# A change to a kernel

A Trainium2 kernel in raw Bass. Each change is traced through the code before it is run; then its result is given, and at the end why.

## The inputs

From the reference program:

~~~python
kernel_name = 'mk_xattn_ffn_d1_seqx_r2_c2380f'
_drawn_inputs = setup_inputs
def setup_inputs(seed: int=0):
    np.random.seed(seed)
    _w = jnp.asarray
    def _rec_inputs():
        import jax
        import jax.numpy as jnp
        _rk = jax.random.key(seed)
        x = -0.0003929 + 0.9999 * jax.random.normal(jax.random.fold_in(_rk, 1), (8, 512, 2048), jnp.float32)
        _lenS = 512 - jax.random.randint(jax.random.fold_in(_rk, 7), (8,), 0, max(1, 512 // 4) + 1, jnp.int32)
        _lenS2 = 512 - jax.random.randint(jax.random.fold_in(_rk, 8), (8,), 0, max(1, 512 // 4) + 1, jnp.int32)
        _ctx_4096P = jax.random.normal(jax.random.fold_in(_rk, 11), (8, 16, 2048), jnp.float32)
        _ctx_4096c = jax.random.dirichlet(jax.random.fold_in(_rk, 511), 0.3 * jnp.ones((16,), jnp.float32), (8, 512))
        _ctx_4096t = jnp.einsum('bsk,bkd->bsd', _ctx_4096c, _ctx_4096P)
        _ctx_4096t = _ctx_4096t * jax.lax.rsqrt(jnp.mean(jnp.square(_ctx_4096t)) + 1e-12) * 0.953939
        ctx_4096 = 2.81802e-05 + 1.00001 * (_ctx_4096t + 0.3 * jax.random.normal(jax.random.fold_in(_rk, 611), (8, 512, 2048), jnp.float32))
        return (x, ctx_4096)
    x, ctx_4096 = _rec_inputs()
    def _L0_xattn_setup():
        import jax, jax.numpy as jnp
        import numpy as np
        EMB_DIM = 256
        HEADS = 8
        key = jax.random.key(seed)
        kq, kk, kv = jax.random.split(key, 3)
        B, C, N = (8, EMB_DIM, 2048)
        q = jax.random.normal(kq, (B, C, N), dtype=jnp.float32)
        k = jax.random.normal(kk, (B, C, N), dtype=jnp.float32)
        v = jax.random.normal(kv, (B, C, N), dtype=jnp.float32)
        return {'q': q, 'k': k, 'v': v}
    _L0_xattn_all = _L0_xattn_setup()
    _L0_xattn_in = {k: v for k, v in _L0_xattn_all.items() if k in ()}
    del _L0_xattn_all
    def _L0_ffn_setup():
        import jax, jax.numpy as jnp
        import numpy as np
        LORA_SCALE = 16.0 / jnp.sqrt(16.0)
        TOP_K = 2
        key = jax.random.key(seed)
        k1, k2, k3, k4 = jax.random.split(key, 4)
        B_, S, D, O, E, R = (4, 1024, 2048, 2048, 4, 16)
        x = jax.random.normal(k1, (B_, S, D), dtype=jnp.float32)
        router_w = jax.random.normal(k2, (E, D), dtype=jnp.float32) * 0.02
        A = jax.random.normal(k3, (E, R, D), dtype=jnp.float32) * 0.02
        B = jax.random.normal(k4, (O,), dtype=jnp.float32)
        B = jax.random.normal(k4, (E, O, R), dtype=jnp.float32) * 0.02
        return {'x': x, 'router_w': router_w, 'A': A, 'B': B}
    _L0_ffn_all = _L0_ffn_setup()
    _L0_ffn_in = {k: v for k, v in _L0_ffn_all.items() if k in ('router_w', 'A', 'B')}
    del _L0_ffn_all
    return {'x': x, 'ctx_4096': ctx_4096, 'L0_ffn_router_w': _L0_ffn_in['router_w'], 'L0_ffn_A': _L0_ffn_in['A'], 'L0_ffn_B': _L0_ffn_in['B']}
def setup_inputs(seed=0):
    import zlib
    import numpy as np
    out = dict(_drawn_inputs(seed))
    spreads = {}
    factors = {}
    for name, (base, spread) in spreads.items():
        noise = np.random.default_rng([zlib.crc32(name.encode()), seed]).standard_normal(out[name].shape)
        drawn = base * np.exp(spread * noise) if base else spread * noise
        out[name] = jnp.asarray(drawn.astype(out[name].dtype))
    for name, factor in factors.items():
        out[name] = (out[name] * factor).astype(out[name].dtype)
    return out
~~~

## The kernel

This version passes the check below. Parts that the changes do not touch are left out, as marked.

~~~python
from contextlib import ExitStack
import concourse.bass as bass
from concourse import mybir
P = 128
ALU = mybir.AluOpType
ACT = mybir.ActivationFunctionType
AX = mybir.AxisListType
F32 = mybir.dt.float32
F32R = mybir.dt.float32r
BF16 = mybir.dt.bfloat16
EPS = 1e-5
LORA_SCALE = 4.0
RING = 4
G = 4
CH = 4
DH = 64
class Tile:
    def __init__(self, turn, c):
        self.turn, self.c = turn, c
    def __add__(self, n):
        return Tile(self.turn, self.c + n)
    def __sub__(self, n):
        return Tile(self.turn, self.c - n)
    def count(self, per_tile, more=0):
        return self.turn * (4 * per_tile) + (self.c * per_tile + more)
    def uses(self, by=1):
        return self.turn * by + (self.c // RING) * by
    @property
    def slot(self):
        return self.c % RING
    @property
    def par(self):
        return self.c % 2
    def live(self, tiles):
        return not isinstance(self.turn, int) or 0 <= 4 * self.turn + self.c < tiles
def after(eng, sem, value):
    if not isinstance(value, int) or value > 0:
        eng.wait_ge(sem, value)
def run_slots(nc, eng, first, last, loop_first, loop_last, body):
    turns = (loop_last - loop_first + 1) // 4
    for s in range(first, loop_first):
        body(Tile(0, s))
    with eng.Fori(0, turns) as turn:
        for j in range(4):
            body(Tile(turn, loop_first + j))
    for s in range(loop_first + 4 * turns, last + 1):
        body(Tile(0, s))
def repeat(eng, times, body):
    with eng.Fori(0, times):
        body()
def xattn_lora_moe_kernel(nc, x, ctx_in, router_w, A, B, out):
    NB, C, N = x.shape
    E, R, _ = A.shape
    ER = E * R
    NT = NB * C // P
    NCH = N // P
    W = N // G
    NQ = 96
    assert NCH == G * CH and ER == 64 and ER + E <= NQ and W == 512 and P == 2 * DH
    x_rows = x.rearrange("b c n -> (b c) n")
    ctx_rows = ctx_in.rearrange("b c n -> (b c) n")
    out_rows = out.rearrange("b c n -> (b c) n")
    with ExitStack() as stack:
        def sb(name, shape, dt=F32):
            return stack.enter_context(nc.sbuf_tensor(name, shape, dt))
        def bank(name, shape=(P, 512)):
            return stack.enter_context(nc.psum_tensor(name, list(shape), F32))
        def sem(name):
            return stack.enter_context(nc.semaphore(name))
# ... lines 70 to 94 left out
        rstd2 = sb("rstd2", [P, RING])
        cen = sb("cen", [P, NQ])
        lmax = sb("lmax", [P, 1])
        lbias = sb("lbias", [P, 1])
# ... lines 99 to 103 left out
        gsum = sb("gsum", [P, 1])
        grec = sb("grec", [P, 1])
        cen_scaled = sb("cen_scaled", [P, ER])
        mid = sb("mid", [P, ER])
        mid_hl = sb("mid_hl", [P, 2, ER], F32R)
        midT = sb("midT", [P, P], F32R)
        ident = sb("ident", [P, P])
        minus_half = sb("minus_half", [P, 1])
        ones = sb("ones", [P, P])
        order_mask = sb("order_mask", [P, E, 2 * E])
        w_rows = sb("w_rows", [NQ, N])
        wT = sb("wT", [P, NCH, NQ])
        w_sums = sb("w_sums", [P, NQ])
        b_rows = sb("b_rows", [P, E, NCH, R])
        b_twice = sb("b_twice", [P, NCH, 2, E, R])
        b_hi = sb("b_hi", [P, N], F32R)
        b_lo = sb("b_lo", [P, N], F32R)
        ctxT_ps = bank("ctxT_ps")
        attn_ps = bank("attn_ps")
        x1T_ps = bank("x1T_ps")
        delta_ps = bank("delta_ps")
        kv_ps = bank("kv_ps")
        raw_ps = bank("raw_ps")
        num_ps = bank("num_ps", (P, 2, 512))
        last_delta = [delta_ps, attn_ps, ctxT_ps, kv_ps]
        spare = [x1T_ps, delta_ps, raw_ps]
        ctx_landed = [sem(f"ctx_landed{i}") for i in range(RING)]
        ctx0_landed = [sem(f"ctx0_landed{g}") for g in range(G - 1)]
        x_landed = [sem(f"x_landed{i}") for i in range(RING)]
        out_stored = [sem(f"out_stored{i}") for i in range(RING)]
        w_landed = sem("w_landed")
        r_landed = sem("r_landed")
        b_landed = [sem(f"b_landed{e}") for e in range(E)]
        ident_zeroed = sem("ident_zeroed")
        ident_made = sem("ident_made")
        pool_consts = sem("pool_consts")
        w_pad = sem("w_pad")
        wT_turned = sem("wT_turned")
        wT_copied = sem("wT_copied")
        w_summed = sem("w_summed")
        w_sums_copied = sem("w_sums_copied")
        b_twice_made = sem("b_twice_made")
        b_turned = sem("b_turned")
        b_hi_made = sem("b_hi_made")
        b_lo_made = sem("b_lo_made")
        ctxT_done = sem("ctxT_done")
        kv_done = sem("kv_done")
        num_done = sem("num_done")
        attn_done = sem("attn_done")
        x1T_done = sem("x1T_done")
        raw_done = sem("raw_done")
        midT_done = sem("midT_done")
# ... lines 156 to 194 left out
        def cols(g):
            return slice(g * W, (g + 1) * W)
        def ending(t):
            return isinstance(t.turn, int) and t.c >= NT - 2
        def delta_bank(t, g):
            return last_delta[g] if ending(t) else delta_ps
        WARM_UP = 10
        POOL_CONSTS = 8 + 2 * (E - 1)
        block = stack.enter_context(nc.Block())
        @block.sync
        def _(sp):
            def load_ctx(t):
                sp.dma_start(ctx_sb[:, t.slot, :], ctx_rows[bass.ts(t.count(1), P), :]).then_inc(ctx_landed[t.slot], 16)
            def load_x(t):
                sp.dma_start(x_sb[:, t.slot, :], x_rows[bass.ts(t.count(1), P), :]).then_inc(x_landed[t.slot], 16)
            for g in range(G):
                landed = ctx0_landed[g] if g < G - 1 else ctx_landed[0]
                sp.dma_start(ctx_sb[:, 0, cols(g)], ctx_rows[0:P, cols(g)]).then_inc(landed, 16)
            load_ctx(Tile(0, 1))
            load_x(Tile(0, 0))
            sp.dma_start(w_rows[0:ER, :], A.rearrange("e r n -> (e r) n")).then_inc(w_landed, 16)
            sp.wait_ge(w_pad, 1)
            sp.dma_start(w_rows[ER:ER + E, :], router_w).then_inc(r_landed, 16)
            load_ctx(Tile(0, 2))
            load_x(Tile(0, 1))
            for e in range(E):
                sp.dma_start(b_rows[:, e, :, :], B[e].rearrange("(p j) r -> p j r", j=NCH)).then_inc(b_landed[e], 16)
            load_ctx(Tile(0, 3))
            load_x(Tile(0, 2))
            load_x(Tile(0, 3))
            def slot(s):
                if (s - 4).live(NT):
                    t = s - 4
                    if isinstance(t.turn, int) and t.c == NT - 1:
                        for g in range(G):
                            sp.wait_ge(out_made, t.count(G, g + 1))
                            sp.dma_start(out_rows[t.c * P:(t.c + 1) * P, cols(g)],
                                         x1_sb[:, t.slot, cols(g)]).then_inc(out_stored[t.slot], 16)
                        return
                    after(sp, out_made, t.count(G, G))
                    sp.dma_start(out_rows[bass.ts(t.count(1), P), :], x1_sb[:, t.slot, :]).then_inc(out_stored[t.slot], 16)
                if (s + 4).live(NT):
                    if s.live(NT):
                        after(sp, ctxT_done, s.count(G, G))
                    load_ctx(s + 4)
                if (s + 3).live(NT) and (s - 1).live(NT):
                    after(sp, x1_made, (s - 1).count(G, G))
                    load_x(s + 3)
            run_slots(nc, sp, 0, NT + 3, 4, NT - 5, slot)
            for i in range(RING):
                sp.wait_ge(out_stored[i], 16 * (NT // RING + (G - 1 if i == Tile(0, NT - 1).slot else 0)))
        @block.gpsimd
        def _(pool):
            pool.memset(ident[:], 0.0).then_inc(ident_zeroed, 1)
            pool.wait_ge(ident_zeroed, 1)
            pool.affine_select(out=ident[:], in_=ident[:], compare_op=ALU.not_equal, fill=1.0, base=0,
                               pattern=[[-1, P]], channel_multiplier=1).then_inc(ident_made, 1)
            pool.wait_ge(ident_made, 1)
            order = order_mask
            fills = [(ones[:], 1.0), (vT[:, 0, :, P:P + 2], 1.0), (vT[:, 1, :, P:P + 2], 1.0), (kv_bd[:], 0.0),
                     (minus_half[:], -0.5), (order[:], 0.0)]
            fills += [(kv_bd[h * DH:(h + 1) * DH, :, h * (DH + 1) + DH:h * (DH + 1) + DH + 1], 1.0) for h in range(2)]
            fills += [(order[:, e, e + 1:E], 1.0) for e in range(E - 1)]
            fills += [(order[:, e, E:E + e], 1.0) for e in range(1, E)]
            assert len(fills) == POOL_CONSTS
            for n, (what, value) in enumerate(fills):
                if n >= 1:
                    pool.wait_ge(pool_consts, n)
                pool.memset(what, value).then_inc(pool_consts, 1)
            def root(t, var, rstd, ready, made):
                if t.live(NT):
                    after(pool, ready, t.count(1, 1))
                    pool.tensor_tensor(rstd[:, t.slot:t.slot + 1], var[:, t.slot:t.slot + 1], minus_half[:],
                                       ALU.pow).then_inc(made, 1)
            def slot(s):
                root(s - 3, var2e, rstd2, var2e_made, rstd2_made)
                t = s + 1
                if t.live(NT) and not (isinstance(t.turn, int) and t.c < 2):
                    after(pool, kmax_made, t.count(1, 1))
                    pool.tensor_tensor(ctx_sb[:, t.slot, :], ctx_sb[:, t.slot, :],
                                       kmax[:, t.slot:t.slot + 1].to_broadcast([P, N]),
                                       ALU.subtract).then_inc(ctx_shifted, 1)
                root(s + 1, var1e, rstd1, var1e_made, rstd1_made)
            run_slots(nc, pool, -1, NT + 2, 4, NT - 2, slot)
        @block.tensor
        def _(pe):
            pe.wait_ge(ident_made, 1)
            def turn_identity():
                for _ in range(4):
                    pe.transpose(raw_ps[:, 0:P], ident[:], ident[:])
            repeat(pe, WARM_UP, turn_identity)
            def turn_w():
                pe.wait_ge(w_landed, 16)
                pe.wait_ge(r_landed, 16)
                for g in range(G):
                    if g >= 3:
                        pe.wait_ge(wT_copied, g - 2)
                    for j in range(CH):
                        c = g * CH + j
                        mm = pe.transpose(spare[g % 3][:, j * NQ:(j + 1) * NQ], w_rows[:, c * P:(c + 1) * P],
                                          ident[0:NQ, 0:NQ])
                    mm.then_inc(wT_turned, 1)
            def sum_w():
                pe.wait_ge(pool_consts, POOL_CONSTS)
                pe.wait_ge(wT_copied, G)
                for c in range(NCH):
                    mm = pe.matmul(raw_ps[:, 0:NQ], ones[:], wT[:, c, :], start=(c == 0), stop=(c == NCH - 1))
                mm.then_inc(w_summed, 1)
            def turn_b(g):
                if g == 0:
                    pe.wait_ge(b_twice_made, 2)
                    pe.wait_ge(wT_copied, G)
                if g >= 2:
                    pe.wait_ge(b_lo_made, g - 1)
                for j in range(CH):
                    mm = pe.transpose(spare[g % 2][:, j * P:(j + 1) * P],
                                      b_twice[:, g * CH + j, :, :, :].rearrange("p d e r -> p (d e r)"), ident[:])
                mm.then_inc(b_turned, 1)
            def turn_ctx(t, g):
                if not t.live(NT):
                    return
                if isinstance(t.turn, int) and t.c == 0 and g < G - 1:
                    pe.wait_ge(ctx0_shifted, g + 1)
                elif g == 0 or isinstance(t.turn, int) and t.c == 0:
                    after(pe, ctx_shifted, t.count(1, 1))
                after(pe, kvT_made, t.count(2 * G, 2 * g))
                for j in range(CH):
                    c = g * CH + j
                    mm = pe.transpose(ctxT_ps[:, j * P:(j + 1) * P], ctx_sb[:, t.slot, c * P:(c + 1) * P], ident[:])
                mm.then_inc(ctxT_done, 1)
            def kv(t, g):
                if not t.live(NT):
                    return
                if g == 0:
                    after(pe, kv_copied, t.count(2))
                after(pe, kvT_made, t.count(2 * G, 2 * g + 2))
                for j in range(CH):
                    mm = pe.matmul(kv_ps[:, 0:P + 2], ekT[:, g % 2, j, :], vT[:, g % 2, j, :],
                                   start=(g == 0 and j == 0), stop=(g == G - 1 and j == CH - 1))
                mm.then_inc(kv_done, 1)
            def numerator(t, g):
                if not t.live(NT):
# ... lines 337 to 341 left out
                for j in range(CH):
                    c = g * CH + j
                    at = (j % 2) * 2 * (DH + 1)
                    mm = pe.matmul(num_ps[:, j // 2, at:at + 2 * (DH + 1)], q_sb[:, t.par, c * P:(c + 1) * P],
                                   kv_bd[:, t.par, :], start=True, stop=True)
                mm.then_inc(num_done, 1)
            def turn_attn(t, g):
                if not t.live(NT):
                    return
                after(pe, attnT_made, t.count(G, g + 1))
                after(pe, x1_made, t.count(G, g))
                for j in range(CH):
                    mm = pe.transpose(attn_ps[:, j * P:(j + 1) * P], attnT[:, g % 2, j, :], ident[:])
                mm.then_inc(attn_done, 1)
            def turn_x1(t, g):
                if not t.live(NT):
                    return
                after(pe, x1_made, t.count(G, g + 1))
                after(pe, x1T_copied, t.count(G, g))
                for j in range(CH):
                    c = g * CH + j
                    mm = pe.transpose(x1T_ps[:, j * P:(j + 1) * P], x1_sb[:, t.slot, c * P:(c + 1) * P], ident[:])
                mm.then_inc(x1T_done, 1)
            def project(t, g):
                if not t.live(NT):
                    return
                if g == 0:
                    after(pe, cen_made, t.count(1))
                after(pe, x1T_copied, t.count(G, g + 1))
                for j in range(CH):
                    mm = pe.matmul(raw_ps[:, 0:NQ], x1T[:, g % 2, j, :], wT[:, g * CH + j, :],
                                   start=(g == 0 and j == 0), stop=(g == G - 1 and j == CH - 1))
                mm.then_inc(raw_done, 1)
            def turn_mid(t):
                if not t.live(NT):
                    return
                after(pe, mid_lo_made, t.count(1, 1))
                after(pe, out_made, (t - 1).count(G, 1) if ending(t - 1) else t.count(G))
                pe.transpose(delta_ps[:, 0:P], mid_hl[:].rearrange("p d m -> p (d m)").bitcast(F32),
                             ident[:]).then_inc(midT_done, 1)
            def delta(t, g):
                if not t.live(NT):
                    return
                after(pe, midT_copied, t.count(1, 1))
                ps = delta_bank(t, g)
                if not ending(t):
                    after(pe, out_made, t.count(G, g))
                elif ending(t - 1):
                    pe.wait_ge(out_made, (t - 1).count(G, g + 1))
                pe.matmul(ps[:], midT[:], b_hi[:, cols(g)], start=True, stop=False)
                pe.matmul(ps[:], midT[:], b_lo[:, cols(g)], start=False, stop=True).then_inc(delta_done, 1)
            def slot(s):
                early = isinstance(s.turn, int)
                if early and s.c == 1:
                    turn_b(0)
                    turn_b(1)
                if early and s.c == 2:
                    pe.wait_ge(w_sums_copied, 1)
                    pe.wait_ge(b_lo_made, G)
                for g in range(G):
                    turn_ctx(s, g)
                    if g >= 1:
                        kv(s, g - 1)
                    turn_x1(s - 2, g)
                    if g >= 1:
                        project(s - 2, g - 1)
                        turn_attn(s - 1, g - 1)
                    if g == 2:
                        turn_mid(s - 3)
                    numerator(s - 1, g)
                    if g == 0 and not ending(s - 4):
                        delta(s - 4, G - 1)
                    if g >= 2 and not ending(s - 3):
                        delta(s - 3, g - 2)
                kv(s, G - 1)
                project(s - 2, G - 1)
                turn_attn(s - 1, G - 1)
                if ending(s - 3):
                    for g in range(G):
                        delta(s - 3, g)
                else:
                    delta(s - 3, G - 2)
                if early and s.c == 0:
                    turn_w()
                if early and s.c == 1:
                    turn_b(2)
                    turn_b(3)
                    sum_w()
            run_slots(nc, pe, 0, NT + 3, 4, NT - 1, slot)
        @block.scalar
        def _(act):
            def copy_wT():
                for g in range(G):
                    act.wait_ge(wT_turned, g + 1)
                    act.activation(wT[:, g * CH:(g + 1) * CH, :],
                                   spare[g % 3][:, 0:CH * NQ].rearrange("p (j w) -> p j w", j=CH),
                                   ACT.Copy).then_inc(wT_copied, 1)
            def copy_w_sums():
                act.wait_ge(w_summed, 1)
                act.activation(w_sums[:], raw_ps[:, 0:NQ], ACT.Copy).then_inc(w_sums_copied, 1)
            def b_high(g):
                act.wait_ge(b_turned, g + 1)
                act.activation(b_hi[:].rearrange("k (p j) -> k j p", j=NCH)[:, g * CH:(g + 1) * CH, :],
                               spare[g % 2][:].rearrange("k (j p) -> k j p", j=CH), ACT.Copy).then_inc(b_hi_made, 1)
            def transposed_ctx(t, g):
                if not t.live(NT):
                    return
                after(act, ctxT_done, t.count(G, g + 1))
                after(act, kv_done, t.count(G, g - 1))
                act.activation(vT[:, g % 2, :, 0:P], ctxT_ps[:].rearrange("p (j c) -> p j c", j=CH),
                               ACT.Copy).then_inc(kvT_made, 1)
                act.activation(ekT[:, g % 2, :, :], ctxT_ps[:].rearrange("p (j c) -> p j c", j=CH),
                               ACT.Exp).then_inc(kvT_made, 1)
            def query(t, g):
                if not t.live(NT):
                    return
                if g == 0:
                    after(act, nbias1_made, t.count(1, 1))
                after(act, num_done, (t - 2).count(G, g + 1))
                act.activation(q_sb[:, t.par, cols(g)], x_sb[:, t.slot, cols(g)], ACT.Exp,
                               bias=nbias1[:, t.slot:t.slot + 1],
                               scale=rstd1[:, t.slot:t.slot + 1]).then_inc(q_made, 1)
            def copy_x1T(t, g):
                if not t.live(NT):
                    return
                after(act, x1T_done, t.count(G, g + 1))
                after(act, raw_done, t.count(G, g - 1))
                act.activation(x1T[:, g % 2, :, :], x1T_ps[:].rearrange("p (j c) -> p j c", j=CH),
                               ACT.Copy).then_inc(x1T_copied, 1)
            def square(t, g):
                if not t.live(NT):
                    return
                if g == 0:
                    after(act, negmean2_made, t.count(1, 1))
                after(act, squares_made, t.count(G, g - 1))
                act.activation(junk[:, g % 2, :], x1_sb[:, t.slot, cols(g)], ACT.Square,
                               bias=negmean2[:, t.slot:t.slot + 1],
                               accum_out=x1_sq[:, t.slot, g:g + 1]).then_inc(squares_made, 1)
            def copy_kv(t):
                if not t.live(NT):
                    return
                after(act, rz_made, t.count(1, 1))
                after(act, num_done, (t - 1).count(G))
                for h in range(2):
                    rows = slice(h * DH, (h + 1) * DH)
                    act.activation(kv_bd[rows, t.par, h * (DH + 1):h * (DH + 1) + DH], kv_ps[rows, h * DH:(h + 1) * DH],
                                   ACT.Copy, scale=rz[rows, t.slot:t.slot + 1]).then_inc(kv_copied, 1)
            def gate_exp(t):
                if not t.live(NT):
                    return
                after(act, lbias_made, t.count(1, 1))
                act.activation(gexp[:], cen[:, ER:ER + E], ACT.Exp, bias=lbias[:, 0:1],
                               scale=rstd2[:, t.slot:t.slot + 1]).then_inc(gexp_made, 1)
            def copy_midT(t):
                if not t.live(NT):
                    return
                after(act, midT_done, t.count(1, 1))
                after(act, delta_done, t.count(G))
                act.activation(midT[:], delta_ps[:, 0:P], ACT.Copy).then_inc(midT_copied, 1)
            def slot(s):
                early = isinstance(s.turn, int)
                if early and s.c == 1:
                    b_high(0)
                    b_high(1)
                for g in range(G):
                    transposed_ctx(s, g)
                    copy_x1T(s - 2, g)
                    if g == 2:
                        copy_midT(s - 3)
                    if not (early and s.c == 0):
                        query(s, g)
                    if g == 0:
                        gate_exp(s - 3)
                    square(s - 2, g)
                    if early and s.c == 0 and g == G - 1:
                        for first_g in range(G):
                            query(s, first_g)
                        copy_wT()
                copy_kv(s)
                if early and s.c == 1:
                    b_high(2)
                    b_high(3)
                    copy_w_sums()
            act.wait_ge(pool_consts, POOL_CONSTS)
            run_slots(nc, act, 0, NT + 2, 4, NT - 1, slot)
        @block.vector
        def _(dve):
            def b_twice_parts():
                for e in range(E):
                    dve.wait_ge(b_landed[e], 16)
                for d in range(2):
                    dve.tensor_copy(b_twice[:, :, d, :, :], b_rows[:].rearrange("p e j r -> p j e r")).then_inc(b_twice_made, 1)
            def b_low(groups):
                for g in groups:
                    dve.wait_ge(b_hi_made, g + 1)
                    both = spare[g % 2]
                    hi = b_hi[:].rearrange("k (p j) -> k j p", j=NCH)[:, g * CH:(g + 1) * CH, :]
                    lo = b_lo[:].rearrange("k (p j) -> k j p", j=NCH)[:, g * CH:(g + 1) * CH, :]
                    dve.tensor_tensor(lo, both[:].rearrange("k (j p) -> k j p", j=CH), hi,
                                      ALU.subtract).then_inc(b_lo_made, 1)
            def max_part(t, g):
                if not t.live(NT):
                    return
                if isinstance(t.turn, int) and t.c == 0:
                    dve.wait_ge(ctx0_landed[g] if g < G - 1 else ctx_landed[0], 16)
                elif g == 0:
                    after(dve, ctx_landed[t.slot], t.uses(16) + 16)
                dve.tensor_reduce(kmax_parts[:, t.slot, g:g + 1], ctx_sb[:, t.slot, cols(g)], AX.X,
                                  ALU.max).then_inc(kmax_parts_made, 1)
            def max_whole(t):
                if not t.live(NT):
                    return
                after(dve, kmax_parts_made, t.count(G, G))
                dve.tensor_reduce(kmax[:, t.slot:t.slot + 1], kmax_parts[:, t.slot, :], AX.X,
                                  ALU.max).then_inc(kmax_made, 1)
            def bn_part(t, g):
                if not t.live(NT):
                    return
                if g == 0:
                    after(dve, x_landed[t.slot], t.uses(16) + 16)
                dve.bn_stats(bn_parts[:, t.slot, g, :], x_sb[:, t.slot, cols(g)]).then_inc(bn_parts_made, 1)
            def ln1(t, step):
                if not t.live(NT):
                    return
                i = t.slot
                if step == 0:
                    dve.bn_aggr(bn_out[:, i, :], bn_parts[:, i, :, :].rearrange("p g s -> p (g s)")).then_inc(bn_made, 1)
                if step == 1:
                    after(dve, bn_made, t.count(1, 1))
                    dve.tensor_scalar(var1e[:, i:i + 1], bn_out[:, i, 1:2], EPS, None, ALU.add).then_inc(var1e_made, 1)
                if step == 2:
                    after(dve, rstd1_made, t.count(1, 1))
                    dve.tensor_scalar(nbias1[:, i:i + 1], bn_out[:, i, 0:1], rstd1[:, i:i + 1], -1.0, ALU.mult,
                                      ALU.mult).then_inc(nbias1_made, 1)
            def bn_all(t):
                if t.live(NT):
                    after(dve, bn_parts_made, t.count(G, G))
            def kv_recip(t):
                if not t.live(NT):
                    return
                after(dve, kv_done, t.count(G, G))
                dve.reciprocal(rz[:, t.slot:t.slot + 1], kv_ps[:, P:P + 1]).then_inc(rz_made, 1)
            heads = num_ps[:, :, 0:4 * (DH + 1)].rearrange("p b (k w) -> p b k w", w=DH + 1)
            def den_recip(t, g):
                if not t.live(NT):
                    return
                after(dve, num_done, t.count(G, g + 1))
                dve.reciprocal(rden[:], heads[:, :, :, DH]).then_inc(rden_made, 1)
            def normalise(t, g):
                if not t.live(NT):
                    return
                after(dve, rden_made, t.count(G, g + 1))
                after(dve, attn_done, t.count(G, g - 1))
                dve.tensor_tensor(attnT[:, g % 2, :, :].rearrange("p (b j) (h d) -> p b (j h) d", b=2, h=2),
                                  heads[:, :, :, 0:DH], rden[:].unsqueeze(3).to_broadcast([P, 2, CH, DH]),
                                  ALU.mult).then_inc(attnT_made, 1)
            def add_x(t, g):
                if not t.live(NT):
                    return
                if g == 0:
                    after(dve, out_stored[t.slot], t.uses(16))
                after(dve, attn_done, t.count(G, g + 1))
                dve.scalar_tensor_tensor(out=x1_sb[:, t.slot, cols(g)], in0=attn_ps[:], scalar=kmax[:, t.slot:t.slot + 1],
                                         in1=x_sb[:, t.slot, cols(g)], op0=ALU.add, op1=ALU.add,
                                         accum_out=x1_sums[:, t.slot, g:g + 1]).then_inc(x1_made, 1)
            def mean2(t, step):
                if not t.live(NT):
                    return
                i = t.slot
                if step == 0:
                    after(dve, x1_made, t.count(G, G))
                    dve.tensor_reduce(x1_sum[:, i:i + 1], x1_sums[:, i, :], AX.X, ALU.add).then_inc(x1_sum_made, 1)
                if step == 1:
                    after(dve, x1_sum_made, t.count(1, 1))
                    dve.tensor_scalar(negmean2[:, i:i + 1], x1_sum[:, i:i + 1], -1.0 / N, None,
                                      ALU.mult).then_inc(negmean2_made, 1)
            def gate(t, step):
                if not t.live(NT):
# ... lines 620 to 624 left out
                if step == "variance sum":
                    after(dve, squares_made, t.count(G, G))
                    dve.tensor_reduce(var2[:, i:i + 1], x1_sq[:, i, :], AX.X, ALU.add).then_inc(var2_made, 1)
                if step == "centre":
                    after(dve, raw_done, t.count(G, G))
                    dve.scalar_tensor_tensor(out=cen[:], in0=w_sums[:], scalar=negmean2[:, i:i + 1],
                                             in1=raw_ps[:, 0:NQ], op0=ALU.mult, op1=ALU.add).then_inc(cen_made, 1)
                if step == "variance":
                    after(dve, var2_made, t.count(1, 1))
                    dve.tensor_scalar(var2e[:, i:i + 1], var2[:, i:i + 1], 1.0 / N, EPS, ALU.mult,
                                      ALU.add).then_inc(var2e_made, 1)
                if step == "logit maximum":
                    after(dve, cen_made, t.count(1, 1))
                    dve.tensor_reduce(lmax[:], lg, AX.X, ALU.max).then_inc(lmax_made, 1)
                if step == "greater":
                    dve.tensor_tensor(beats[:, :, 0:E], them, it, ALU.is_gt).then_inc(beats_made, 1)
                if step == "logit bias":
                    after(dve, rstd2_made, t.count(1, 1))
                    after(dve, lmax_made, t.count(1, 1))
                    dve.tensor_scalar(lbias[:], lmax[:], rstd2[:, i:i + 1], -1.0, ALU.mult,
                                      ALU.mult).then_inc(lbias_made, 1)
                if step == "greater or equal":
                    dve.tensor_tensor(beats[:, :, E:2 * E], them, it, ALU.is_ge).then_inc(beats_made, 1)
                if step == "mask":
                    after(dve, beats_made, t.count(2, 2))
                    dve.tensor_tensor(beats_m[:], beats[:], order_mask[:], ALU.mult).then_inc(beats_masked, 1)
                if step == "rank":
                    after(dve, beats_masked, t.count(1, 1))
                    dve.tensor_reduce(rank[:], beats_m[:], AX.X, ALU.add).then_inc(rank_made, 1)
                if step == "select":
                    after(dve, rank_made, t.count(1, 1))
                    after(dve, gexp_made, t.count(1, 1))
                    dve.scalar_tensor_tensor(out=gsel[:], in0=rank[:], scalar=2.0, in1=gexp[:], op0=ALU.is_lt,
                                             op1=ALU.mult, accum_out=gsum[:]).then_inc(gsel_made, 1)
                if step == "over sum":
                    after(dve, gsel_made, t.count(1, 1))
                    dve.reciprocal(grec[:], gsum[:]).then_inc(grec_made, 1)
                if step == "scaled middle":
                    dve.tensor_scalar(cen_scaled[:], cen[:, 0:ER], rstd2[:, i:i + 1], LORA_SCALE, ALU.mult,
                                      ALU.mult).then_inc(cen_scaled_made, 1)
                if step == "middle":
                    after(dve, cen_scaled_made, t.count(1, 1))
                    after(dve, grec_made, t.count(1, 1))
                    dve.scalar_tensor_tensor(out=mid[:].rearrange("p (e r) -> p e r", e=E),
                                             in0=cen_scaled[:].rearrange("p (e r) -> p e r", e=E),
                                             scalar=grec[:, 0:1], in1=gsel[:].unsqueeze(2).to_broadcast([P, E, R]),
                                             op0=ALU.mult, op1=ALU.mult).then_inc(mid_made, 1)
                if step == "high part":
                    after(dve, mid_made, t.count(1, 1))
# ... lines 674 to 677 left out
                    dve.tensor_tensor(mid_hl[:, 1, :], mid[:], mid_hl[:, 0, :], ALU.subtract).then_inc(mid_lo_made, 1)
            def add_delta(t, g):
                if not t.live(NT):
                    return
                after(dve, delta_done, t.count(G, g + 1))
                dve.tensor_tensor(x1_sb[:, t.slot, cols(g)], delta_bank(t, g)[:], x1_sb[:, t.slot, cols(g)],
                                  ALU.add).then_inc(out_made, 1)
            def slot(s):
                early = isinstance(s.turn, int)
                if early and s.c == NT + 2:
                    last_gates(s - 3)
                    return
                if early and s.c == 1:
                    b_low((0, 1))
                if early and s.c == 0:
                    ln1(s, 2)
                    kv_recip(s)
                gate(s - 3, "variance sum")
                gate(s - 3, "centre")
                if not (early and s.c == 0):
                    ln1(s, 2)
                gate(s - 3, "variance")
                gate(s - 3, "logit maximum")
                gate(s - 3, "greater")
                den_recip(s - 1, 0)
                max_part(s + 2, 0)
# ... lines 704 to 722 left out
                bn_part(s + 1, 1)
                den_recip(s - 1, 2)
                max_part(s + 2, 2)
                normalise(s - 1, 2)
                if not ending(s - 3):
                    add_delta(s - 3, 0)
                max_part(s + 2, 3)
                bn_part(s + 1, 2)
                add_x(s - 1, 2)
                den_recip(s - 1, 3)
                max_whole(s + 2)
                bn_part(s + 1, 3)
                normalise(s - 1, 3)
                if not ending(s - 3):
                    add_delta(s - 3, 1)
                bn_all(s + 1)
                if not (early and s.c == 0):
                    kv_recip(s)
                ln1(s + 1, 0)
                add_x(s - 1, 3)
                ln1(s + 1, 1)
                mean2(s - 1, 0)
                if not ending(s - 3):
                    add_delta(s - 3, 2)
                mean2(s - 1, 1)
                if early and s.c == -2:
                    dve.wait_ge(kmax_made, 1)
                    for g in range(G):
                        dve.tensor_scalar(ctx_sb[:, 0, cols(g)], ctx_sb[:, 0, cols(g)], kmax[:, 0:1], None,
                                          ALU.subtract).then_inc(ctx0_shifted if g < G - 1 else ctx_shifted, 1)
                if early and s.c == -1:
                    dve.wait_ge(kmax_made, 2)
                    dve.tensor_scalar(ctx_sb[:, 1, :], ctx_sb[:, 1, :], kmax[:, 1:2], None,
                                      ALU.subtract).then_inc(ctx_shifted, 1)
                if early and s.c == 0:
                    b_twice_parts()
                if early and s.c == 1:
                    b_low((2, 3))
                    dve.wait_ge(pool_consts, POOL_CONSTS)
                    dve.wait_ge(w_sums_copied, 1)
            def last_gates(t):
                gate(t, "centre")
                gate(t, "variance sum")
                gate(t, "logit maximum")
                gate(t, "greater")
                gate(t, "variance")
                gate(t, "greater or equal")
                add_delta(t - 1, 0)
                gate(t, "mask")
                gate(t, "logit bias")
                gate(t, "rank")
                gate(t, "scaled middle")
                add_delta(t - 1, 1)
                gate(t, "select")
                gate(t, "over sum")
                gate(t, "middle")
                gate(t, "high part")
                gate(t, "low part")
                for g in (2, 3):
                    add_delta(t - 1, g)
                for g in range(G):
                    add_delta(t, g)
            dve.memset(w_rows[ER:NQ, :], 0.0).then_inc(w_pad, 1)
            run_slots(nc, dve, -2, NT + 3, 5, NT - 3, slot)
_INS = ["x", "ctx_4096", "L0_ffn_router_w", "L0_ffn_A", "L0_ffn_B"]
_OUTS = [((8, 512, 2048), "float32")]
def kernel(**inputs):
# ... lines 790 to 795 left out
    for name in _INS:
        a = _np.ascontiguousarray(inputs[name])
        arrays[f"in_{name}_dram"] = a
        args.append(nc.dram_tensor(f"in_{name}_dram", a.shape, _mybir.dt.from_np(a.dtype), kind="ExternalInput").ap())
    for i, (shape, dtype) in enumerate(_OUTS):
        dt = _mybir.dt.from_np(_np.dtype(dtype))
        args.append(nc.dram_tensor(f"out_{i}_dram", shape, dt, kind="ExternalOutput").ap())
# ... lines 803 to 806 left out
~~~

## The check

Each version is built for the chip and then run in the instruction-level simulator with its race detector on. The run must end, and the outputs must be finite and agree with the reference within bounds. A version can fail by a data race, a semaphore race, a deadlock, NaN or inf, wrong values, a read of memory that it has not written, or a refusal by the build. The simulator fills memory that was never written with NaN and refuses most reads of bytes that still belong to an earlier tile.

## Change 1, to the kernel above

~~~diff
--- before.py
+++ after.py
@@ -113,6 +113,8 @@
         order_mask = sb("order_mask", [P, E, 2 * E])
         w_rows = sb("w_rows", [NQ, N])
         wT = sb("wT", [P, NCH, NQ])
+        w_row_sums = sb("w_row_sums", [NQ, 1])
+        w_row_sums_wide = sb("w_row_sums_wide", [NQ, P])
         w_sums = sb("w_sums", [P, NQ])
         b_rows = sb("b_rows", [P, E, NCH, R])
         b_twice = sb("b_twice", [P, NCH, 2, E, R])
@@ -126,7 +128,8 @@
         raw_ps = bank("raw_ps")
         num_ps = bank("num_ps", (P, 2, 512))
         last_delta = [delta_ps, attn_ps, ctxT_ps, kv_ps]
-        spare = [x1T_ps, delta_ps, raw_ps]
+        w_banks = [x1T_ps, delta_ps, raw_ps, attn_ps]
+        b_banks = [x1T_ps, delta_ps, raw_ps, delta_ps]
         ctx_landed = [sem(f"ctx_landed{i}") for i in range(RING)]
         ctx0_landed = [sem(f"ctx0_landed{g}") for g in range(G - 1)]
         x_landed = [sem(f"x_landed{i}") for i in range(RING)]
@@ -140,6 +143,8 @@
         w_pad = sem("w_pad")
         wT_turned = sem("wT_turned")
         wT_copied = sem("wT_copied")
+        w_row_sums_made = sem("w_row_sums_made")
+        w_row_sums_wide_made = sem("w_row_sums_wide_made")
         w_summed = sem("w_summed")
         w_sums_copied = sem("w_sums_copied")
         b_twice_made = sem("b_twice_made")
@@ -212,9 +217,9 @@
                 sp.dma_start(ctx_sb[:, 0, cols(g)], ctx_rows[0:P, cols(g)]).then_inc(landed, 16)
             load_ctx(Tile(0, 1))
             load_x(Tile(0, 0))
-            sp.dma_start(w_rows[0:ER, :], A.rearrange("e r n -> (e r) n")).then_inc(w_landed, 16)
             sp.wait_ge(w_pad, 1)
             sp.dma_start(w_rows[ER:ER + E, :], router_w).then_inc(r_landed, 16)
+            sp.dma_start(w_rows[0:ER, :], A.rearrange("e r n -> (e r) n")).then_inc(w_landed, 16)
             load_ctx(Tile(0, 2))
             load_x(Tile(0, 1))
             for e in range(E):
@@ -287,27 +292,25 @@
                 pe.wait_ge(w_landed, 16)
                 pe.wait_ge(r_landed, 16)
                 for g in range(G):
-                    if g >= 3:
-                        pe.wait_ge(wT_copied, g - 2)
                     for j in range(CH):
                         c = g * CH + j
-                        mm = pe.transpose(spare[g % 3][:, j * NQ:(j + 1) * NQ], w_rows[:, c * P:(c + 1) * P],
+                        mm = pe.transpose(w_banks[g][:, j * NQ:(j + 1) * NQ], w_rows[:, c * P:(c + 1) * P],
                                           ident[0:NQ, 0:NQ])
                     mm.then_inc(wT_turned, 1)
-            def sum_w():
-                pe.wait_ge(pool_consts, POOL_CONSTS)
+            def spread_w_sums():
+                pe.wait_ge(w_row_sums_wide_made, 1)
                 pe.wait_ge(wT_copied, G)
-                for c in range(NCH):
-                    mm = pe.matmul(raw_ps[:, 0:NQ], ones[:], wT[:, c, :], start=(c == 0), stop=(c == NCH - 1))
-                mm.then_inc(w_summed, 1)
+                pe.matmul(raw_ps[:, 0:NQ], w_row_sums_wide[:], ident[0:NQ, 0:NQ], start=True,
+                          stop=True).then_inc(w_summed, 1)
             def turn_b(g):
                 if g == 0:
                     pe.wait_ge(b_twice_made, 2)
-                    pe.wait_ge(wT_copied, G)
-                if g >= 2:
-                    pe.wait_ge(b_lo_made, g - 1)
+                if g == 2:
+                    pe.wait_ge(w_sums_copied, 1)
+                if g == 3:
+                    pe.wait_ge(b_lo_made, 2)
                 for j in range(CH):
-                    mm = pe.transpose(spare[g % 2][:, j * P:(j + 1) * P],
+                    mm = pe.transpose(b_banks[g][:, j * P:(j + 1) * P],
                                       b_twice[:, g * CH + j, :, :, :].rearrange("p d e r -> p (d e r)"), ident[:])
                 mm.then_inc(b_turned, 1)
             def turn_ctx(t, g):
@@ -392,11 +395,9 @@
                 pe.matmul(ps[:], midT[:], b_lo[:, cols(g)], start=False, stop=True).then_inc(delta_done, 1)
             def slot(s):
                 early = isinstance(s.turn, int)
-                if early and s.c == 1:
-                    turn_b(0)
-                    turn_b(1)
                 if early and s.c == 2:
-                    pe.wait_ge(w_sums_copied, 1)
+                    pe.wait_ge(b_lo_made, G - 1)
+                if early and s.c == 3:
                     pe.wait_ge(b_lo_made, G)
                 for g in range(G):
                     turn_ctx(s, g)
@@ -413,6 +414,10 @@
                         delta(s - 4, G - 1)
                     if g >= 2 and not ending(s - 3):
                         delta(s - 3, g - 2)
+                    if early and s.c == 1 and g == 1:
+                        spread_w_sums()
+                        for b_g in range(G - 1):
+                            turn_b(b_g)
                 kv(s, G - 1)
                 project(s - 2, G - 1)
                 turn_attn(s - 1, G - 1)
@@ -424,9 +429,7 @@
                 if early and s.c == 0:
                     turn_w()
                 if early and s.c == 1:
-                    turn_b(2)
-                    turn_b(3)
-                    sum_w()
+                    turn_b(G - 1)
             run_slots(nc, pe, 0, NT + 3, 4, NT - 1, slot)
         @block.scalar
         def _(act):
@@ -434,7 +437,7 @@
                 for g in range(G):
                     act.wait_ge(wT_turned, g + 1)
                     act.activation(wT[:, g * CH:(g + 1) * CH, :],
-                                   spare[g % 3][:, 0:CH * NQ].rearrange("p (j w) -> p j w", j=CH),
+                                   w_banks[g][:, 0:CH * NQ].rearrange("p (j w) -> p j w", j=CH),
                                    ACT.Copy).then_inc(wT_copied, 1)
             def copy_w_sums():
                 act.wait_ge(w_summed, 1)
@@ -442,7 +445,7 @@
             def b_high(g):
                 act.wait_ge(b_turned, g + 1)
                 act.activation(b_hi[:].rearrange("k (p j) -> k j p", j=NCH)[:, g * CH:(g + 1) * CH, :],
-                               spare[g % 2][:].rearrange("k (j p) -> k j p", j=CH), ACT.Copy).then_inc(b_hi_made, 1)
+                               b_banks[g][:].rearrange("k (j p) -> k j p", j=CH), ACT.Copy).then_inc(b_hi_made, 1)
             def transposed_ctx(t, g):
                 if not t.live(NT):
                     return
@@ -500,28 +503,29 @@
                 act.activation(midT[:], delta_ps[:, 0:P], ACT.Copy).then_inc(midT_copied, 1)
             def slot(s):
                 early = isinstance(s.turn, int)
-                if early and s.c == 1:
-                    b_high(0)
-                    b_high(1)
                 for g in range(G):
                     transposed_ctx(s, g)
                     copy_x1T(s - 2, g)
                     if g == 2:
                         copy_midT(s - 3)
+                    if early and s.c == 1 and g < 2:
+                        query(s - 1, 2 + g)
                     if not (early and s.c == 0):
                         query(s, g)
                     if g == 0:
                         gate_exp(s - 3)
                     square(s - 2, g)
-                    if early and s.c == 0 and g == G - 1:
-                        for first_g in range(G):
-                            query(s, first_g)
-                        copy_wT()
+                    if early and s.c == 1 and g == 1:
+                        copy_w_sums()
+                        for b_g in range(G - 1):
+                            b_high(b_g)
                 copy_kv(s)
+                if early and s.c == 0:
+                    query(s, 0)
+                    query(s, 1)
+                    copy_wT()
                 if early and s.c == 1:
-                    b_high(2)
-                    b_high(3)
-                    copy_w_sums()
+                    b_high(G - 1)
             act.wait_ge(pool_consts, POOL_CONSTS)
             run_slots(nc, act, 0, NT + 2, 4, NT - 1, slot)
         @block.vector
@@ -531,10 +535,18 @@
                     dve.wait_ge(b_landed[e], 16)
                 for d in range(2):
                     dve.tensor_copy(b_twice[:, :, d, :, :], b_rows[:].rearrange("p e j r -> p j e r")).then_inc(b_twice_made, 1)
+            def sum_w():
+                dve.wait_ge(w_landed, 16)
+                dve.wait_ge(r_landed, 16)
+                dve.tensor_reduce(w_row_sums[:], w_rows[:], AX.X, ALU.add).then_inc(w_row_sums_made, 1)
+                dve.wait_ge(pool_consts, POOL_CONSTS)
+                dve.wait_ge(w_row_sums_made, 1)
+                dve.tensor_scalar(w_row_sums_wide[:], ones[0:NQ, :], w_row_sums[:, 0:1], None,
+                                  ALU.mult).then_inc(w_row_sums_wide_made, 1)
             def b_low(groups):
                 for g in groups:
                     dve.wait_ge(b_hi_made, g + 1)
-                    both = spare[g % 2]
+                    both = b_banks[g]
                     hi = b_hi[:].rearrange("k (p j) -> k j p", j=NCH)[:, g * CH:(g + 1) * CH, :]
                     lo = b_lo[:].rearrange("k (p j) -> k j p", j=NCH)[:, g * CH:(g + 1) * CH, :]
                     dve.tensor_tensor(lo, both[:].rearrange("k (j p) -> k j p", j=CH), hi,
@@ -687,8 +699,6 @@
                 if early and s.c == NT + 2:
                     last_gates(s - 3)
                     return
-                if early and s.c == 1:
-                    b_low((0, 1))
                 if early and s.c == 0:
                     ln1(s, 2)
                     kv_recip(s)
@@ -732,6 +742,8 @@
                 den_recip(s - 1, 3)
                 max_whole(s + 2)
                 bn_part(s + 1, 3)
+                if early and s.c == 1:
+                    b_low((0, 1, 2))
                 normalise(s - 1, 3)
                 if not ending(s - 3):
                     add_delta(s - 3, 1)
@@ -756,8 +768,9 @@
                                       ALU.subtract).then_inc(ctx_shifted, 1)
                 if early and s.c == 0:
                     b_twice_parts()
+                    sum_w()
                 if early and s.c == 1:
-                    b_low((2, 3))
+                    b_low((3,))
                     dve.wait_ge(pool_consts, POOL_CONSTS)
                     dve.wait_ge(w_sums_copied, 1)
             def last_gates(t):
~~~

### Trace

1. The hunks in order.
 - New SBUF `w_row_sums` [96,1] and `w_row_sums_wide` [96,128], under 1 KiB per partition.
 - `spare` becomes `w_banks` (x1T, delta, raw, attn) and `b_banks` (x1T, delta, raw, delta).
 - New semaphores `w_row_sums_made` and `w_row_sums_wide_made`.
 - SP: the `w_rows[0:ER]` load moves behind `wait_ge(w_pad, 1)` and the router load.
 - PE: `turn_w` loses its `wT_copied` wait; `sum_w` becomes `spread_w_sums`, one matmul; `turn_b` waits change; slot 1 runs `spread_w_sums` and `turn_b(0..2)` after g == 1, `turn_b(3)` at its end; slots 2 and 3 wait on `b_lo_made` 3 and 4.
 - ACT: query of tile 0 is split between slots 0 and 1; `copy_wT` follows `copy_kv(0)`; `copy_w_sums` and `b_high(0..2)` follow g == 1 of slot 1; `b_high(3)` ends it.
 - DVE: `sum_w` in slot 0 after `b_twice_parts`; `b_low((0,1,2))` in slot 1 after `bn_part(s+1,3)`; `b_low((3,))` at its end.

2. SP order. `dve.memset(w_rows[ER:NQ, :], 0.0).then_inc(w_pad, 1)` is the first DVE instruction and waits on nothing, so SP's wait is met. The loads write rows 64..67 and 0..63, each with its own semaphore. Rows 68..95 are zero from the memset. `w_pad` reaching 1 precedes the router DMA, and `r_landed` 16 covers both for later readers.

3. Bank use by `turn_w` at the end of PE slot 0. Group 3 writes `attn_ps`. Is another access open there? `turn_attn(s-1, ...)` in slot 0 has tile -1, not live, so nothing wrote attn earlier. `raw_ps` had the warm-up transposes by PE itself, in PE order. The groups use four different banks, so the removed `wT_copied` wait has no bank to guard. Each fills 4*96 = 384 columns, inside 512.

4. Who next writes `attn_ps`? `turn_attn(0, 0)` in slot 1, inside `if g >= 1`, at g = 1, before `spread_w_sums()` supplies `wait_ge(wT_copied, G)`. Its waits are `attnT_made >= 1` and `x1_made >= 0`, the latter skipped. Does `attnT_made >= 1` imply that ACT has read attn in `copy_wT` g = 3? The chain: attnT(0,0) needs rden from `num_done >= 1`, which is `numerator(0, 0)` in PE slot 1, g = 0. The waits of `numerator` are left out in part (lines 337 to 341); they must cover `q_made` and `kv_copied`, which that data needs. ACT slot 0 runs `copy_kv(0)`, then `query(0,0)`, `query(0,1)`, then `copy_wT`. So `numerator(0,0)` can follow `q_made` 1, before `copy_wT` has even started.

5. Is there another tie? PE in slot 1 runs `turn_ctx(1, 0)`, which waits `after(pe, kvT_made, t.count(2 * G, 2 * g))` = 8 + 0 = 8; those increments come from ACT slot 0, before `copy_wT`. At g = 1, `turn_ctx(1, 1)` waits `kvT_made >= 10`. These two come from `transposed_ctx(1, 0)` in ACT slot 1, which is queued after `copy_wT`. ACT runs strictly in order, and the Trainium skill's PSUM page calls its queue strict FIFO. Then `kv(1, 0)` also waits `kvT_made >= 10`. PE issues `turn_attn(0, 0)` only after both. Thus the attn read by `copy_wT(3)` was issued at least two ACT instructions (vT copy, ekT exp) before the increment that reached 10.

6. Does completion of that later ACT instruction order the earlier read for the race detector? Increments fire on completion and ACT is in order, so an increment from a later compute instruction on the same engine implies the earlier compute instruction has finished. The kernel already leans on this elsewhere: `transposed_ctx` waits for `kv_done` count, while PE's `turn_ctx` relies on ekT's `kvT_made` increment for the vT read too. The write of attn at `turn_attn(0,0)` is therefore ordered after the read of group 3.

7. The other banks of `w_banks`. `x1T_ps`: next written by `turn_b(0)`, behind `spread_w_sums` with `wT_copied >= 4`. `delta_ps`: `turn_b(1)`, likewise. `raw_ps`: written by the spread matmul itself behind the same wait. No `turn_x1` or `project` is live in slot 1 (tile -1).

8. `spread_w_sums`: out[m, n] = sum over k of wide[k, m] * ident[k, n] = w_row_sums[n] on every m. K = 96, M = 128, N = 96, fp32; the lhsT is [96,128], rhs [96,96], out `raw_ps[:, 0:NQ]` [128,96]. It matches `w_sums` [P, NQ] and equals the former ones-matmul. Summing 2048 floats on DVE in fp32 differs only in rounding order.

9. DVE `sum_w`: `w_row_sums` is written by a reduction over [96, 2048], waited by `w_row_sums_made`, then read as a pointer scalar. `ones` is guarded by `pool_consts`. `ones[0:NQ, :]` and the output both start at partition 0. `pool_consts` is reached without DVE, so no cycle. DVE slot 0 places it after `b_twice_parts`; `b_landed` comes from SP's loads, which at that stage wait only `w_pad`.

10. `turn_b` waits. g = 0: `b_twice_made >= 2` from DVE slot 0. g = 2 writes `raw_ps` after `w_sums_copied`, ACT's read of the spread result. g = 3 reuses `delta_ps` of g = 1: `b_lo_made >= 2` comes after b_low(1), which waited `b_hi_made >= 2`, so both readers are done. g = 1 uses delta, g = 0 x1T: first uses after `wT_copied`. ACT and DVE on one bank: b_low(g) follows `b_hi_made >= g+1`, so they are ordered.

11. Deadlock through PE slot 1. PE after g = 1 waits `w_row_sums_wide_made` (DVE slot 0) and then `w_sums_copied` from ACT slot 1. What must ACT pass to reach `copy_w_sums`? At g = 0: `transposed_ctx(1,0)` needs ctxT_done 5; `query(0,2)`, `query(1,0)`. At g = 1: `transposed_ctx(1,1)` needs ctxT_done 6, issued by PE before the spread; `query(0,3)`, `query(1,1)`. `query(1,0)` needs `nbias1_made >= 2`, i.e. DVE `ln1(1, 2)` in slot 1, near its top (`if not (early and s.c == 0)`), after DVE slot 0 ends. So is DVE slot 0 able to end?

12. DVE slot 0 waits: `kv_recip(0)` on kv_done 4, from PE slot 0's end; tile 2's ctx and x tile 1, loads without late waits. `ctx_landed` for tile 2 and x come from SP prefix. `sum_w` waits on `w_landed`. No wait on PE slot 1. `rstd1_made` for tile 1 comes from Pool slot 0, `root(s+1)`, whose preceding shift of tile t = s+1 = 1 is skipped by `t.c < 2`. Fine. `copy_kv(0)` needs `rz_made` 1, given at the head of DVE slot 0 after kv_done 4, with PE's `kv(0, 3)` needing `kvT_made` 8 from ACT slot 0. PE `turn_w` follows and `copy_wT` gets it.

13. DVE slot 1: before b_low it runs `den_recip(0, g)` for g = 0..3, `normalise(0, 0..2)` and `add_x(0, 0..2)`. `add_x(0,2)` needs attn_done >= 3 and `den_recip(0,3)` needs num_done 4. PE reaches these at g = 3 of slot 1: `turn_attn(0,2)` and `numerator(0,3)`, after the mid-slot block. That block waits only `w_sums_copied`, not b_lo, so PE passes. `turn_b(2)` is before them and uses raw. `turn_attn(0,2)` needs attnT 3 from `normalise(0,2)`, before `add_x(0,2)`. `normalise(0,2)` needs rden 3, attn_done 1 + ... = count(4, 1) = 1; fine.

14. `numerator(0,2)` and (0,3) need q_made 3 and 4. ACT issues `query(0,2)` in slot 1 g = 0 and `query(0,3)` at g = 1. Interleaved: `query(0,2)`, `query(1,0)`, `query(0,3)`, `query(1,1)`. Does a `q_made` threshold still name the right piece? The printed code increments q_made per query in ACT order: 0,0 ->1; 0,1 ->2; 0,2 ->3; 1,0 ->4; 0,3 ->5; 1,1 ->6; then 1,2 ->7; 1,3 ->8. If `numerator(0,3)` waits `q_made >= 4` in count style, it is met by `query(1,0)`, before `query(0,3)` has written `q_sb[:, 0, cols(3)]`.

15. Is it ordered otherwise? The numerator waits are in the omitted lines, so the threshold form is unseen; test independent order. PE reaches `numerator(0,3)` in slot 1 at g = 3, after the g == 1 block, in which `turn_b(2)` waits `w_sums_copied >= 1`. `copy_w_sums` is placed after the g = 1 body of ACT slot 1, behind `query(0,3)`. So `query(0,3)` has finished. `numerator(0,2)` at g = 2 is behind the same wait. For tile 1, all eight are in by the end of slot 1, and numerator(1, 0) runs in slot 2: thresholds 5..8. `numerator(1,0)` at >= 5 needs `query(1,0)` (4th), done. (1,1) at >= 6, done at 6. All hold.

16. Buffers of q: parity 0 for tile 0, 1 for tile 1; `query(2,0)` waits num_done 1. x slot 0 is read by `query(0,2..3)` in slot 1; the reload `load_x` of tile 4 waits `x1_made` 4, which follows num_done and attn of all groups of tile 0. `nbias1`/`rstd1` are ring-slotted by 4.

17. DVE must finish `b_low((0,1,2))` in slot 1: needs b_hi 3 from ACT after g == 1, needing b_turned 3. Good. ACT then needs ctxT_done 7 at g = 2: PE after the block; `turn_ctx(1,2)` waits kvT_made 12, ACT slot 1 g = 1, earlier. `normalise(0,3)` and `add_x(0,3)` follow b_low; PE's `turn_attn(0,3)` precedes `turn_b(3)`. `turn_b(3)` waits b_lo 2. `b_high(3)` follows `copy_kv(1)`, whose `rz_made` 2 comes from `kv_recip(1)` in DVE slot 1, before `b_low((3,))`. No cycle.

18. PE slot 2 opens with `b_lo_made >= 3`: x1T and raw are free for `turn_x1(0)` and `project(0)`. Slot 3 opens with `b_lo_made >= 4` before `delta_ps` is written by `turn_mid(0)`. `w_sums` is read by DVE after its own `w_sums_copied` wait. `cen_made` guards raw later.

19. Forecast. The riskiest new accesses are `attn_ps` at `turn_attn(0,0)`, closed by `kvT_made >= 10` behind `copy_wT`, and `q_sb` groups 2 and 3 of tile 0 under the reordered `q_made`, closed by `wait_ge(w_sums_copied, 1)` in `turn_b(2)`. One residue: a detector that treats `q_made` increments from one in-order engine is content. No fault was found, so a pass is the likelier result.

Verdict before the run: it passes the check (chance of passing: 82 in 100).

### Result

The version passed the check.

## Why change 1 passed

A near version deadlocked:

~~~text
DeadlockException: Deadlock detected!
simulate(): machine quiescent with 47 timeline(s) still parked — deadlock:
  core 0 I-1818: parked on SemWait { wait: SyncWait { sync_type: semaphore, id: 135, ant_name: Some("ctxT_done"), wait_mode: sem_ge_imm, wait_value: Some(7), wait_reg: None }, receive_overhead_ns: 4 }
  core 0 I-2382: parked on SemWait { wait: SyncWait { sync_type: semaphore, id: 138, ant_name: Some("attn_done"), wait_mode: sem_ge_imm, wait_value: Some(2), wait_reg: None }, receive_overhead_ns: 7 }
[cut]
~~~

From that version to this one:

~~~diff
--- before.py
+++ after.py
@@ -516,5 +516,5 @@
                         gate_exp(s - 3)
                     square(s - 2, g)
-                    if early and s.c == 1 and g == 2:
+                    if early and s.c == 1 and g == 1:
                         copy_w_sums()
                         for b_g in range(G - 1):
~~~

The change could most easily break where PE and ACT trade results in slot 1. After g == 1, PE runs `spread_w_sums()` and `turn_b(0..2)`, and `turn_b(2)` stops at `pe.wait_ge(w_sums_copied, 1)`. Only `copy_w_sums` raises that semaphore. This version places it under `if early and s.c == 1 and g == 1:`. ACT reaches it after `transposed_ctx(1, 1)`, which needs `ctxT_done` 6, and PE issued that transpose before its block.

The near version had `g == 2`. ACT must then first run `transposed_ctx(1, 2)`, which waits for `ctxT_done >= 4 + 3 = 7`. PE gives that in `turn_ctx(1, 2)`, behind the block where it waits for `w_sums_copied`. The message shows the wait on `ctxT_done` 7. The wait on `attn_done` 2 is likely DVE in `add_x(0, 1)`, a victim, since `turn_attn(0, 1)` also comes at PE's g = 2. PE's own wait is not in the printed part of the message, so naming it is a likely reading.

The deciding rule comes from the code: each engine meets its waits in written order, so ACT's copy must stand before any wait on transposes that PE issues after its block. ACT's in-order queue is also on the PSUM skill page.

On a chip. No chip run of this version is shown, and a pass in the simulator leaves that open.

The trace in hindsight. Steps 11 and 17 decided it. Step 11 lists what ACT passes before `copy_w_sums`, ending at `ctxT_done` 6, and step 17 gets 7 from PE after the block; the near run fails on exactly that 7. Step 6's example is wrong, though its conclusion stands: the vT copy has its own `.then_inc(kvT_made, 1)`, so `turn_ctx` counts that read directly and does not infer it from ekT's increment. Step 13's "waits only `w_sums_copied`" is too narrow: the block also waits for `w_row_sums_wide_made`, `wT_copied` and `b_twice_made`, which slot 0 supplies. Steps 4, 14 and 15 rest partly on the left-out waits of `numerator`, as the trace says. Step 13 places `normalise` and `add_x` of groups 0 and 1, and part of that order lies in the left-out lines of the DVE `slot`. The result settles, in the simulator, the doubts over `attn_ps` and the interleaved `q_made` counts.

To carry over. When setup work is moved into the middle of a group loop on two engines, list every wait that each engine passes before its half. Where one half waits for the other, that other half may not sit behind a wait that the first engine satisfies only after its own half.
